# A change to a kernel

A Trainium2 kernel in raw Bass for eight cores. Each change is traced through the code before it is run; then its result is given, and at the end why.

## The inputs

From the reference program:

~~~python
kernel_name = 'mk_vit_tower_d1_tok_img512_r4_0fbce1'
~~~

The reference program's inputs, by name, type and shape, before any split over the cores:

~~~text
x: float32 [16, 128, 60, 108]
L0_tok_W: float32 [128, 6272]
L0_tok_b: float32 [128]
L0_attn_qkv_w: float32 [384, 128]
L0_attn_qkv_b: float32 [384]
L0_attn_out_w: float32 [128, 128]
L0_attn_out_b: float32 [128]
L0_ffn_ln1_g: float32 [128]
L0_ffn_ln1_b: float32 [128]
L0_ffn_Wq: float32 [128, 128]
L0_ffn_bq: float32 [128]
L0_ffn_Wk: float32 [128, 128]
L0_ffn_bk: float32 [128]
L0_ffn_Wv: float32 [128, 128]
L0_ffn_bv: float32 [128]
L0_ffn_Wo: float32 [128, 128]
L0_ffn_bo: float32 [128]
L0_ffn_gate_W: float32 [128, 8]
L0_ffn_gate_b: float32 [8]
L0_ffn_W1: float32 [8, 128, 512]
L0_ffn_b1: float32 [8, 512]
L0_ffn_W2: float32 [8, 512, 128]
L0_ffn_b2: float32 [8, 128]
~~~

## The kernel

This version passes the check below. Parts that the changes do not touch are left out, as marked.

~~~python
from contextlib import ExitStack
import numpy as np
import concourse.bass as bass
from concourse import mybir
F32 = mybir.dt.float32
F32R = mybir.dt.float32r
BF16 = mybir.dt.bfloat16
I32 = mybir.dt.int32
ALU = mybir.AluOpType
ACT = mybir.ActivationFunctionType
AX = mybir.AxisListType
CORES = 8
B_ALL, C, HI, WI = 16, 128, 60, 108
B = B_ALL // CORES
KH, STRIDE, PAD = 7, 3, 3
HO, WO = (HI + 2 * PAD - KH) // STRIDE + 1, (WI + 2 * PAD - KH) // STRIDE + 1
TAPS = KH * KH
L = HO * WO
HL = L // 2
H, HD = 8, C // 8
KB = 120
NB = L // KB
HB = NB // 2
GH = 4
NG = H // GH
# ... lines 26 to 35 stand in the diff
EPS = 1e-5
SCALE = 1.0 / float(HD) ** 0.5
SLOTS = KB
TILES = (L + E * (SLOTS - 1)) // SLOTS
GROUPS = ((0, 4), (4, 3), (7, 3), (10, 3))
assert GROUPS[-1][0] + GROUPS[-1][1] == TILES
GW = GROUPS[0][1] * SLOTS
# ... lines 43 to 47 left out
CHUNKS = (((0, 11), (11, 10), (21, 10)), ((27, 11), (38, 11), (49, 11)))
FIRST_ROW = (-PAD, STRIDE * HROWS - PAD)
CH = len(CHUNKS[0])
# ... lines 51 to 62 stand in the diff
MAX0_AT, MAX0_TAPS = 52, 38
ROWS_AFTER = 6
def unit(u):
    return u // NG % B, u // (NG * B), u % NG
# ... lines 67 to 92 stand in the diff
            step, _, hf = name.partition(".")
# ... lines 94 to 96 left out
        at = (u - 2 * n) * STEPS + s
        if -STEPS <= at < 4 * STEPS:
            yield i, l, at
def unit_stacked(u):
    return ((1, 0), (0, 1), (1, 1))[u // 2]
def chain_no(i, l):
    return l * B + i
# ... lines 104 to 118 left out
DVE_AT = (
# ... lines 120 to 125 left out
    {"add.0": (-3, 1), "centre.0": (-1, 1), "add.1": (2, 1), "centre.1": (3, 0), "split.0": (5, 1),
     "split.1": (6, 0), "choose": (8, 1), "place": (9, 1), "assign": (10, 0), "into.0": (10, 1),
# ... lines 128 to 137 stand in the diff
     "moved.2": (19, 1), "moved.3": (20, 1)},
    {"inverse.0": (-1, 1), "tokens.0": (2, 0), "inverse.1": (4, 1), "tokens.1": (5, 1), "exp": (8, 1),
     "moved.0": (11, 0), "load.0": (11, 1), "slots.0": (11, 1), "slots.1": (12, 0), "load.1": (12, 1),
     "load.2": (14, 1), "load.3": (14, 1), "moved.1": (15, 1), "moved.2": (19, 1), "moved.3": (22, 0),
# ... lines 142 to 151 stand in the diff
PICK_AT = 8
# ... lines 153 to 160 left out
def beside(table, u, s, place):
    for i, l, at in chains(u, s):
        for name, where in table[l + (l == ATT and i == B - 1)].items():
            if where == (at, place):
# ... lines 165 to 185 stand in the diff
        for half in range(2):
            use(f"conv{i}.{half}", "CV")
    for t in range(2 * TAPS):
        for step, n in first_chain(t):
# ... lines 190 to 199 stand in the diff
                use(name)
    for u in range(UNITS):
        for qh in range(2):
# ... lines 203 to 205 left out
    for u in range(UNITS + 4):
        for s in range(STEPS):
            for place in range(2):
                for step, n, i, l in beside(PE_AT, u, s, place):
# ... lines 210 to 216 stand in the diff
    return table
USES = slot_uses()
def slot(name):
    return USES[name][0]
def filled(name):
# ... lines 222 to 229 stand in the diff
    "q1": [C, C], "k1": [C, C], "v1": [C, C], "bv1": [KB, C], "o0": [C, NG, C], "o1": [C, NG, C],
    "gate_w": [C, E], "gate_b": [KB, NB, E], "key": [KB, NB, E], "b1": [C, E * FB], "b2": [1, E * C],
    "ones": [C, C], "earlier": [KB, KB], "steps": [KB, E, NB], "first": [KB, E, E], "last": [1, E, E],
# ... lines 233 to 239 stand in the diff
    with ExitStack() as ctx:
        def sb(name, shape, dt=F32):
            return ctx.enter_context(nc.sbuf_tensor(name, shape, dt))
        def psum(name, shape):
            return ctx.enter_context(nc.psum_tensor(name, shape, F32))
        def sem(name):
            return ctx.enter_context(nc.semaphore(name))
        def halves(ap):
# ... lines 248 to 268 stand in the diff
        expert = [sb(f"expert{i}", [1, TILES], I32) for i in range(B)]
# ... lines 270 to 277 stand in the diff
        row_parts = sb("row_parts", [KB, 2, NB, C], F32R)
        with ExitStack() as early:
            def sb_conv(name, shape, dt=F32):
                return early.enter_context(nc.sbuf_tensor(name, shape, dt, side="right"))
# ... lines 282 to 284 left out
            x_parts = sb_conv("x_parts", [C, 2, 2, XSIZE], F32R)
# ... lines 286 to 298 stand in the diff
        P = [halves(t[0:KB, :]) for t in P_all]
        w2_tile = [t[:, 0:FF].rearrange("p (f n) -> p f n", f=FB) for t in P_all[0:2]]
# ... lines 301 to 310 left out
        def raw_and_parts(m, hf, c):
            row0, rows = CHUNKS[hf][c]
# ... lines 313 to 327 stand in the diff
        w_high, w_split = sem("w_high"), sem("w_split")
        consts_loaded, late_loaded, cleared = sem("consts_loaded"), sem("late_loaded"), sem("cleared")
        raw_in = [sem(f"raw_in{n}") for n in range(len(raw_buffers))]
        x_high, x_split = sem("x_high"), sem("x_split")
        full = {s: sem(f"{s}_full") for s in BANKS}
# ... lines 333 to 342 stand in the diff
        gate_step, gate_exp = sem("gate_step"), sem("gate_exp")
        rows_high, rows_split = sem("rows_high"), sem("rows_split")
        w1_picked, w2_picked = sem("w1_picked"), sem("w2_picked")
        into_ready, back_ready, moved_back = sem("into_ready"), sem("back_ready"), sem("moved_back")
        out_high, out_split = sem("out_high"), sem("out_split")
        weighted_out, y_ready, stored = sem("weighted_out"), sem("y_ready"), sem("stored")
# ... lines 349 to 367 stand in the diff
            def load_rows(m, hf, c):
                row0, rows = CHUNKS[hf][c]
                n = (m * 2 + hf) * CH + c
                if n > 2:
                    sp.wait_ge(x_split, n - 1)
# ... lines 373 to 379 left out
            def load_late(experts):
                for e in experts:
                    sp.dma_start(w1[:, e, :], consts["w1"][:, e, :]).then_inc(late_loaded, 16)
                    sp.dma_start(w2[:, FB * e:FB * (e + 1), :], consts["w2"][:, FB * e:FB * (e + 1), :]).then_inc(late_loaded, 16)
# ... lines 384 to 389 left out
            for name in LOADS:
                sp.dma_start(K[name][:], consts[name]).then_inc(consts_loaded, 16)
            for m, hf in ((0, 1), (1, 0), (1, 1)):
# ... lines 393 to 401 stand in the diff
                sp.dma_start(out[i], y[i][:]).then_inc(stored, 16)
            sp.wait_ge(stored, B * 16)
        @block.tensor
        def _(pe):
            def mm(out_ap, lhsT, rhs, start=True, stop=True, **kw):
                return nc.tensor.matmul(out_ap, lhsT, rhs, start=start, stop=stop, skip_group_check=True, **kw)
            def free(use):
                pe.wait_ge(read[slot(use)], before(use))
# ... lines 410 to 451 left out
            def out_half(l, i, hf):
# ... lines 453 to 457 left out
                for g in range(NG):
                    last = mm(half(use), K[f"o{a}"][:, g, :], on[g][:, cols(hf)], start=(g == 0), stop=(g == NG - 1))
# ... lines 460 to 509 stand in the diff
                pe.wait_ge(tok_ready, i * 2 + hf + 1)
                free(use)
# ... lines 512 to 560 left out
            def down(i, t):
# ... lines 562 to 570 left out
                last.then_inc(full[slot(use)], 1)
            def bring_back(i, t):
                n = i * TILES + t
                pe.wait_ge(out_split, n + 1)
# ... lines 575 to 581 stand in the diff
                                  start=(t == 0 and part == 0), stop=(t == TILES - 1 and part == 1))
                last.then_inc(moved_back, 1)
            pe.wait_ge(cleared, CLEARED)
# ... lines 585 to 588 left out
            for t in range(2 * TAPS):
                conv_tap(1, t // TAPS, t % TAPS)
                for step, hf in first_chain(t):
# ... lines 592 to 595 left out
                    else:
# ... lines 597 to 606 stand in the diff
                        out_half(l, i, n)
                    elif step == "mean":
# ... lines 609 to 619 left out
                    elif step in ("slots", "weights"):
# ... lines 621 to 648 stand in the diff
                        stage(*tile_at(g - lag))
# ... lines 650 to 652 left out
        def _(act):
# ... lines 654 to 667 left out
            def evacuate(i, name, hf):
# ... lines 669 to 671 left out
                nc.scalar.activation(qk[:, z, cols(hf)], half(use), ACT.Identity, bias=vec(f"{name}1")).then_inc(read[slot(use)], 1)
            def high(i, a, hf):
                c = chain_no(i, a)
                if a == 0:
                    act.wait_ge(rope_ready, (2 * i + hf + 1) * 2)
# ... lines 677 to 703 stand in the diff
                k = u * 2 + qh
# ... lines 705 to 707 left out
                nc.scalar.activation(sums[:], sums[:], ACT.Exp, scale=-1.0).then_inc(inverse_ready, 1)
# ... lines 709 to 749 left out
            nc.scalar.activation(minus[:], K["ident"][0:KB, 0:KB], ACT.Copy, scale=-1.0).then_inc(minus_ready, 1)
            evac_conv(0, 0)
            evac_conv(0, 1)
            for hf in range(2):
# ... lines 754 to 767 stand in the diff
                for t in group_tiles(g):
                    picked[i, t] = nc.scalar.value_load(expert[i][:, t:t + 1], min_val=0, max_val=E - 1)
            def chain_steps(u, s, place):
                for step, n, i, l in beside(ACT_AT, u, s, place):
                    if step == "inverse":
                        inverse_deviation(l, i, n)
                    elif step in PIECES:
# ... lines 775 to 782 stand in the diff
                        gate_exps(i)
# ... lines 784 to 789 left out
                    elif step == "load":
# ... lines 791 to 818 stand in the diff
                    hidden(*tile_at(g))
# ... lines 820 to 824 left out
        def _(dve):
# ... lines 826 to 853 left out
            def turn(i, name, hf):
# ... lines 855 to 866 left out
                if turned:
                    for part in (name[0], name):
                        use = f"{part}0.{i}.{hf}"
                        dve.wait_ge(read[slot(use)], filled(use))
                    nc.vector.tensor_tensor(qk[:, z, cols(hf)], xc[:, cols(hf)], sq[:, cols(hf)], ALU.add).then_inc(rope_ready, 1)
# ... lines 872 to 878 stand in the diff
                                        K[f"bv{l}"][:, :].rearrange("p (h d) -> p h d", d=HD).unsqueeze(1).to_broadcast([KB, HB, H, HD]),
# ... lines 880 to 897 stand in the diff
                hold(dve)
                nc.vector.stream_shuffle(sums[:], o_sb[:], [HD + r % HD for r in range(32)]).then_inc(sums_ready, 1)
# ... lines 900 to 952 left out
                nc.vector.tensor_tensor(share, tiles.unsqueeze(1).to_broadcast([KB, E, E]), K["first"][:], ALU.mult).then_inc(gate_step, 1)
# ... lines 954 to 968 left out
                nc.vector.tensor_tensor(share[0:1], tiles[0:1].unsqueeze(1).to_broadcast([1, E, E]), K["last"][:], ALU.mult).then_inc(gate_step, 1)
# ... lines 970 to 988 left out
            def into_slots(i, g):
# ... lines 990 to 992 left out
                    dve.wait_ge(full["CV"], filled(use))
# ... lines 994 to 1001 stand in the diff
                if t == 0:
                    dve.wait_ge(read["CV"], filled(f"slots.1.{i}"))
                if n >= 3:
                    dve.wait_ge(moved_back, n - 2)
                nc.vector.tensor_scalar(back[n % 3][:], slot_line[i], K["slot_no"][:, t:t + 1], None, ALU.is_equal).then_inc(back_ready, 1)
# ... lines 1007 to 1049 left out
            def chain_steps(u, s, place):
                for step, n, i, l in beside(DVE_AT, u, s, place):
# ... lines 1052 to 1068 left out
                        assign_tiles(i)
                    elif step == "diagonal":
# ... lines 1071 to 1088 stand in the diff
                if tile_at(g):
# ... lines 1090 to 1098 left out
        def _(pool):
            for hf in range(2):
                for part in range(2):
                    t = x_part(hf, part).bitcast(F32)
                    pad, inner = ((slice(0, PAD), slice(PAD, XROWS)), (slice(XROWS - 1, XROWS), slice(0, XROWS - 1)))[hf]
                    nc.gpsimd.memset(t[:, pad, :, :], 0.0).then_inc(cleared, 1)
# ... lines 1105 to 1145 stand in the diff
                if p >= 0:
                    pool.wait_ge(full["CV"], filled(f"out{p // B + 1}.{p % B}.{qh}"))
                hold(pool)
                nc.gpsimd.tensor_tensor(on[u % NG][:, cols(qh)], o_sb[:], sums[:], ALU.mult).then_inc(on_ready, 1)
# ... lines 1150 to 1153 left out
            ones(0)
# ... lines 1155 to 1164 stand in the diff
            def chain_steps(u, s):
                for where in range(2):
# ... lines 1167 to 1174 stand in the diff
                n = i * TILES + t
# ... lines 1176 to 1179 left out
                if n >= 2:
                    use = f"up{(n - 2) // TILES}.{(n - 2) % TILES}"
                    pool.wait_ge(full[slot(use)], filled(use))
                    hold(pool)
# ... lines 1184 to 1191 stand in the diff
                    if s == NB + 2:
# ... lines 1193 to 1207 left out
def layouts(p):
# ... lines 1209 to 1218 left out
    def rows(v):
        return np.broadcast_to(v, (KB, C))
    def const(shape, values):
        return np.broadcast_to(np.asarray(values, np.float32), shape)
# ... lines 1223 to 1228 left out
    consts = {
# ... lines 1230 to 1240 left out
        "ones": const((C, C), 1.0), "earlier": np.triu(np.ones((KB, KB), np.float32), 1),
# ... lines 1242 to 1248 stand in the diff
def kernel(**inputs):
# ... lines 1250 to 1263 left out
~~~

## The check

Each version is built for the chip and then run in the instruction-level simulator with its race detector on. The run must end, and the outputs must be finite and agree with the reference within bounds. A version can fail by a data race, a semaphore race, a deadlock, NaN or inf, wrong values, a read of memory that it has not written, or a refusal by the build. The simulator fills memory that was never written with NaN and refuses most reads of bytes that still belong to an earlier tile.

## Change 1, to the kernel above

~~~diff
--- before.py
+++ after.py
@@ -26,10 +26,9 @@
 ATT = 2
 UNITS = ATT * B * NG
 STEPS = 2 * NB
-PAIRS = GH * NB
-MAXIMA = 2 * PAIRS
-HEAD_MAXIMA = 2 * NB
-RING = 6
+GP = GH // 2
+MAXIMA = GP * NB * 2
+RING = 3
 NP = 4
 E, FF = 8, 4 * C
 FB = FF // C
@@ -51,12 +50,14 @@
 RAW_ROWS = 11
 W_CHUNKS = ((0, 8), (8, 16), (16, 24), (24, 32), (32, 40), (40, TAPS))
 BIG_TAPS = 40
-TERMS = ((0, 0), (0, 1), (1, 0), (1, 1), (0, 2), (2, 0))
-FIRST_LOW = 4
+TERMS = ((0, 0), (0, 1), (1, 0))
 SROWS = HD * len(TERMS)
-MAXROW = C - 3
-STACK_IN = 16 * len(TERMS)
-PART_STEPS = 5
+MAX_PARTS = 2
+TROWS = C // 2
+KROWS = SROWS + MAX_PARTS
+STACK_IN = 2 * 16 * len(TERMS)
+ROWS_IN = 16 * GH
+PIECE = HL // 2
 PIECES = ("q", "qp", "k", "kp", "v")
 FIRST_AT = {"mean.0": 4, "mean.1": 5, "var.0": 11, "var.1": 12} | {
     f"{name}.{hf}": 18 + len(PIECES) * hf + n for hf in range(2) for n, name in enumerate(PIECES)}
@@ -67,26 +68,24 @@
 def first_max(t):
     lo, hi = (min(max(0, at - MAX0_AT), MAX0_TAPS) for at in (t, t + 1))
     return range(lo * MAXIMA // MAX0_TAPS, hi * MAXIMA // MAX0_TAPS)
-AHEAD = (0, 0, 0, 0, 0, 0, 2, 0)
-MAX_STEPS = ((0, 10), (1, 9))
-def first_heads(t):
-    ready = {j: next(tap for tap in range(2 * TAPS) if HEAD_MAXIMA * (j + 1) - 1 in first_max(tap)) + ROWS_AFTER for j in range(GH)}
-    return [j for j in range(GH) if min(ready[j], 2 * TAPS) == t]
+ROWS0_AT = MAX0_AT + MAX0_TAPS + ROWS_AFTER
+EVEN_STEPS, ODD_STEPS, ROWS_LAG = (0, 9), (9, 19), 1
+def max_steps(v):
+    if v == 1:
+        return 0, 9
+    start, end = ODD_STEPS if v % 2 else EVEN_STEPS
+    base = (v - 1 - v % 2) * STEPS
+    return base + start, base + end
 def next_max(u, s):
-    if u + 1 >= UNITS:
-        return range(0), range(0)
-    start, steps = MAX_STEPS[u % 2]
-    n = MAXIMA - AHEAD[u]
-    lo, hi = min(max(s - start, 0), steps), min(max(s + 1 - start, 0), steps)
-    return range(AHEAD[u] if s == 0 else 0), range(AHEAD[u] + lo * n // steps, AHEAD[u] + hi * n // steps)
-def heads_of(*maxima):
-    return [n // HEAD_MAXIMA for some in maxima for n in some if n % HEAD_MAXIMA == HEAD_MAXIMA - 1]
-def heads_in(u, s):
-    if s == 0 and u == 0:
-        return 0, range(0)
-    if s == 0:
-        return u, heads_of(*next_max(u - 1, STEPS - 1))
-    return u + 1, heads_of(*next_max(u, s - 1))
+    at, found = u * STEPS + s, []
+    for v in range(1, UNITS):
+        start, end = max_steps(v)
+        if start <= at < end:
+            lo, hi = ((at + d - start) * MAXIMA // (end - start) for d in range(2))
+            found += [(v, n) for n in range(lo, hi)]
+    return found
+def rows_at(u, s):
+    return [v for v in range(1, UNITS) if max_steps(v)[1] - 1 + ROWS_LAG == u * STEPS + s]
 def first_chain(t):
     for name, at in FIRST_AT.items():
         if at == t:
@@ -128,10 +127,9 @@
      "diagonal.0": (11, 0), "into.1": (13, 0), "into.2": (15, 1), "into.3": (19, 0), "diagonal.1": (23, 0)},
 )
 ACT_AT = (
-    {"inverse.0": (2, 0), "inverse.1": (3, 0), "high.0": (5, 1), "middle.0": (7, 0), "high.1": (8, 1),
-     "middle.1": (9, 1)},
-    {"inverse.0": (0, 0), "q.0": (1, 0), "k.0": (2, 0), "high.0": (2, 1), "middle.0": (4, 0),
-     "inverse.1": (5, 0), "q.1": (7, 0), "k.1": (8, 0), "high.1": (8, 1), "middle.1": (9, 0)},
+    {"inverse.0": (2, 0), "inverse.1": (3, 0), "high.0": (5, 1), "high.1": (8, 1)},
+    {"inverse.0": (0, 0), "q.0": (1, 0), "k.0": (2, 0), "high.0": (2, 1),
+     "inverse.1": (5, 0), "q.1": (7, 0), "k.1": (8, 0), "high.1": (8, 1)},
     {"inverse.0": (0, 0), "tokens.0": (3, 1), "inverse.1": (5, 0), "tokens.1": (6, 0), "exp": (10, 1),
      "slots.0": (14, 0), "load.0": (14, 1), "slots.1": (15, 0), "load.1": (15, 1), "weights.0": (16, 0),
      "load.2": (16, 1), "weights.1": (17, 0), "load.3": (17, 1), "moved.0": (18, 0), "moved.1": (19, 0),
@@ -142,10 +140,8 @@
      "weights.0": (24, 0), "weights.1": (25, 1)},
 )
 POOL_AT = (
-    {"normalise.0": (2, 1), "normalise.1": (3, 0), "rest.0": (6, 0), "low.0": (7, 0), "rest.1": (8, 1),
-     "low.1": (9, 1)},
-    {"normalise.0": (0, 0), "rest.0": (2, 1), "low.0": (4, 0), "normalise.1": (5, 1), "rest.1": (8, 1),
-     "low.1": (9, 1)},
+    {"normalise.0": (2, 1), "normalise.1": (3, 0), "low.0": (6, 0), "low.1": (8, 1)},
+    {"normalise.0": (0, 0), "low.0": (2, 1), "normalise.1": (5, 1), "low.1": (8, 1)},
     {"normalise.0": (0, 1), "normalise.1": (5, 1)},
     {"normalise.0": (-1, 1), "normalise.1": (5, 1)},
 )
@@ -165,21 +161,18 @@
                 step, _, number = name.partition(".")
                 yield step, int(number or 0), i, l
 GATE_STEPS, HOT_STEP, SLOT_STEP, EXPERT_STEP, SPREAD_STEP = 22, 6, 15, 20, 21
-def row_uses(u, heads):
-    return [f"rows{u}.{j}.{hf}" for j in heads for hf in range(2)]
 def step_uses(u, s):
-    ahead, more = ([f"max{u + 1}.{n}" for n in some] for some in next_max(u, s))
-    rows = row_uses(*heads_in(u, s))
-    order = ahead + (rows if s == 0 else [])
-    for j in range(GH):
-        order += [f"s{u}.{s}.{j}"] + more[j:j + 1]
-    return order + more[GH:] + (rows if s else [])
+    some = [f"max{v}.{n}" for v, n in next_max(u, s)]
+    order = []
+    for pp in range(GP):
+        order += [f"s{u}.{s}.{pp}"] + some[pp:pp + 1]
+    return order + some[GP:] + [f"rows{v}" for v in rows_at(u, s)]
 def slot_uses():
     table, used, ring = {}, {}, 0
     def use(name, at=None):
         nonlocal ring
         if at is None:
-            at, ring = f"T{ring % RING}", ring + 1
+            at, ring = f"D{ring % RING}", ring + 1
         table[name] = (at, used.get(at, 0))
         used[at] = used.get(at, 0) + 1
     for i in range(B):
@@ -190,10 +183,8 @@
             use(f"{step}0.0.{n}")
         for n in first_max(t):
             use(f"max0.{n}")
-        for name in row_uses(0, first_heads(t)):
-            use(name)
-    for name in row_uses(0, first_heads(2 * TAPS)):
-        use(name)
+        if t == ROWS0_AT:
+            use("rows0")
     for u in range(UNITS):
         for s in range(STEPS):
             for name in step_uses(u, s):
@@ -210,7 +201,6 @@
                     use(names.get(step, step + "{l}.{i}.{n}").format(n=n, i=i, l=l), "CV")
     for i in range(B):
         use(f"acc{i}", "T4")
-        table.setdefault("ring_end", ("T5", used["T5"]))
         for t in range(TILES):
             use(f"up{i}.{t}", f"T{t % 2}")
             use(f"down{i}.{t}", f"T{2 + t % 2}")
@@ -222,8 +212,10 @@
     return USES[name][1] + 1
 def before(name):
     return USES[name][1]
-def pair_no(u, s, pair):
-    return (u * STEPS + s) * 2 + pair
+def pair_no(u, s, pp):
+    return (u * STEPS + s) * GP + pp
+def unit_pairs(g):
+    return range(GP * g, GP * (g + 1))
 LOADS = {
     "vecs": [C, 12], "mean_w": [C, C], "q0": [C, C], "qp0": [C, C], "k0": [C, C], "kp0": [C, C], "v0": [C, C],
     "cos": [C, L], "sin": [C, L], "bv0": [KB, C], "ident": [C, C],
@@ -233,7 +225,7 @@
     "tile_no": [1, TILES, E], "slot_no": [KB, TILES],
 }
 LATE_EXPERTS = (range(0, 3), range(3, 6), range(6, E))
-LATE = {"w1": [C, E, FF], "w2": [C, E * FB, C], "iota": [KB, TILES * SLOTS]}
+LATE = {"w1": [C, E, FF], "w2": [C, E * FB, C], "iota": [KB, GW]}
 VEC = {n: k for k, n in enumerate(
     ["conv_b", "q0", "qp0", "k0", "kp0", "q1", "k1", "o0", "o1", "ln_g", "ln_b", "eps"])}
 def build(nc, x, w_conv, consts, out):
@@ -248,21 +240,24 @@
             return ap.rearrange("p (a b) -> p a b", a=2)
         def cols(hf):
             return slice(hf * HL, (hf + 1) * HL)
-        ring = psum("ring", [128, RING, 512])
-        BANKS = {f"T{n}": ring[:, n:n + 1, :] for n in range(RING)}
+        ring = psum("ring", [128, 2 * RING, 512])
+        BANKS = {f"D{n}": ring[:, 2 * n:2 * n + 2, :] for n in range(RING)}
+        BANKS |= {f"T{n}": ring[:, n:n + 1, :] for n in range(2 * RING)}
         BANKS |= {"O": psum("O", [128, 1, 512]), "CV": psum("CV", [128, 1, 512])}
         results = ring[:, 4:6, 0:HL]
         def bank(use):
             return BANKS[slot(use)][:, 0, :]
         def half(use):
             return BANKS[slot(use)][:, 0, 0:HL]
+        def both(use):
+            return BANKS[slot(use)][:, :, 0:HL]
         K = {name: sb(name, shape) for name, shape in LOADS.items()}
         qk = sb("qk", [C, 2, L])
         hc = [sb(f"hc{i}", [C, L]) for i in range(B)]
         nx = [sb(f"nx{i}", [C, L]) for i in range(B)]
         xc, sq = sb("xc", [C, L]), sb("sq", [C, L])
-        rm = [sb(f"rm{n}", [KB, PAIRS, 2]) for n in range(2)]
-        rmp, minus = sb("rmp", [KB, PAIRS, C - SROWS], BF16), sb("minus", [KB, KB], BF16)
+        rm = [sb(f"rm{n}", [KB, GH, NB, 2]) for n in range(2)]
+        rmp, minus = sb("rmp", [KB, NB, GH, MAX_PARTS], F32R), sb("minus", [KB, KB], F32R)
         gt, gs = sb("gt", [KB, 6, NB, E]), sb("gs", [KB, 6, NB])
         gx, tiles_of = sb("gx", [KB, 2, E * E]), sb("tiles_of", [KB, 3, E])
         ends, chosen = sb("ends", [1, TILES, E]), sb("chosen", [1, TILES])
@@ -270,8 +265,12 @@
         with ExitStack() as early:
             def sb_early(name, shape, dt=F32):
                 return early.enter_context(nc.sbuf_tensor(name, shape, dt))
-            big = sb_early("big", [C, 2 * H * L], BF16)
-            parts = sb_early("parts", [C, 6, L], BF16)
+            w_staged = sb_early("w_staged", [C, BIG_TAPS * C])
+        with ExitStack() as early:
+            def sb_early(name, shape, dt=F32):
+                return early.enter_context(nc.sbuf_tensor(name, shape, dt))
+            big = sb_early("big", [C, H // 2, 2, L], F32R)
+            parts = sb_early("parts", [C, 4, L], F32R)
             v_first = sb_early("v_first", [KB, NB * H * 32])
         into = [sb(f"into{n}", [KB, NB, GW], F32R) for n in range(2)]
         back = [sb(f"back{n}", [SLOTS, L], F32R) for n in range(3)]
@@ -286,13 +285,14 @@
         def sb_late(name, shape, dt=F32):
             return ctx.enter_context(nc.sbuf_tensor(name, shape, dt, side="right"))
         w1, w2 = sb_late("w1", [C, E, FF]), sb_late("w2", [C, E * FB, C])
-        stack_second = sb_late("stack_second", [C, 2 * H * L], BF16)
+        stack_second = sb_late("stack_second", [C, H // 2, 2, L], F32R)
+        max_line = sb_late("max_line", [GH * MAX_PARTS, L], F32R)
         P_all = [sb_late(f"P{n}", [C, 2 * HL]) for n in range(NP)]
         v_second = sb_late("v_second", [KB, NB * H * 32])
         on = [sb_late(f"on{g}", [C, L]) for g in range(NG)]
         o_sb, sums = sb_late("o_sb", [C, HL]), sb_late("sums", [C, HL])
         h1, tok = ([sb_late(f"{name}{i}", [C, L]) for i in range(B)] for name in ("h1", "tok"))
-        iota = sb_late("iota", [KB, TILES * SLOTS])
+        iota = sb_late("iota", [KB, GW])
         sorted_tok = [sb_late(f"sorted_tok{i}", [C, TILES * SLOTS]) for i in range(B)]
         w1_tile, b2_tile = sb_late("w1_tile", [C, 2, FF]), sb_late("b2_tile", [1, 2, C])
         moved = [sb_late(f"moved{n}", [SLOTS, 2, C], F32R) for n in range(2)]
@@ -313,15 +313,14 @@
             n, r = (m * 2 + hf) * CH + c, row0 - FIRST_ROW[hf]
             src = raw_buffers[raw_use(n)[0]][:, 0:rows, :].rearrange("p r (w s) -> p r s w", s=STRIDE)
             return src, *(x_part(hf, part)[:, r:r + rows, :, 1:1 + WI // STRIDE] for part in range(2))
-        stack = [t[:, :].rearrange("p (s h n) -> p s h n", h=H, s=2) for t in (big, stack_second)]
+        stack = [big, stack_second]
         V = [t[:, :].rearrange("p (b h d) -> p b h d", h=H, d=32) for t in (v_first, v_second)]
-        bigf = big[:, :].bitcast(F32)
-        w_raw = [bigf[:, 0:BIG_TAPS * C], qk[:, :, :].rearrange("p a b -> p (a b)")[:, 0:(TAPS - BIG_TAPS) * C]]
+        w_raw = [w_staged[:, :], qk[:, :, :].rearrange("p a b -> p (a b)")[:, 0:(TAPS - BIG_TAPS) * C]]
         diagonal, slot_line = qk[0:KB, 0, :], [qk[0:KB, 1, :], nx[0][0:KB, :]]
         weight_line = [K["cos"], K["sin"]]
         y = hc
         def part_of(n, hf):
-            return parts[:, n:n + 4:3, cols(hf)]
+            return parts[:, n:n + 3:2, cols(hf)]
         def vec(name):
             return K["vecs"][:, VEC[name]:VEC[name] + 1]
         w_in = [sem(f"w_in{c}") for c in range(len(W_CHUNKS))]
@@ -333,10 +332,11 @@
         read = {s: sem(f"{s}_read") for s in BANKS}
         sq_ready, log_ready, rstd_ready, n_ready = sem("sq_ready"), sem("log_ready"), sem("rstd_ready"), sem("n_ready")
         rope_ready = sem("rope_ready")
-        high_ready, rest_ready, mid_ready, low_ready = (sem(f"{n}_ready") for n in ("high", "rest", "mid", "low"))
+        high_ready, low_ready = sem("high_ready"), sem("low_ready")
         ones_ready = sem("ones_ready")
-        stacked = [sem(f"stacked{h}") for h in range(H)]
+        stacked = [sem(f"stacked{p}") for p in range(H // 2)]
         maxima_ready, rowmax_part, minus_ready = sem("maxima_ready"), sem("rowmax_part"), sem("minus_ready")
+        rows_in = sem("rows_in")
         pv_done = sem("pv_done")
         sums_ready, sums_log, inverse_ready, on_ready = sem("sums_ready"), sem("sums_log"), sem("inverse_ready"), sem("on_ready")
         tok_ready = sem("tok_ready")
@@ -349,19 +349,27 @@
         held = {nc.vector.engine: sem("held_vector"), nc.gpsimd.engine: sem("held_gpsimd")}
         ALL_CONSTS = 16 * len(LOADS)
         X_CLEARED = 3 * 2 * 2
-        CLEARED = X_CLEARED + 2
+        CLEARED = X_CLEARED + 1
         LATE_LOADED = 16 * (2 * E + 1)
         def hold(eng):
             eng.sem_inc(held[eng.engine], 1)
         def stack_heads(sp, i, a):
-            c = chain_no(i, a)
-            sp.wait_ge(mid_ready, 2 * (c + 1))
+            if a == 0:
+                sp.wait_ge(ones_ready, i + 1)
+            sp.wait_ge(low_ready, 2 * (chain_no(i, a) + 1))
             for h in range(H):
+                p, row = h // 2, TROWS * (h % 2)
                 for r, (qp, kp) in enumerate(TERMS):
-                    if h == 0 and r == FIRST_LOW:
-                        sp.wait_ge(low_ready, 2 * (c + 1))
-                    sp.dma_start(stack[i][HD * r:HD * (r + 1), :, h, :],
-                                 parts[HD * h:HD * (h + 1), qp:4 + kp:3 + kp - qp, :]).then_inc(stacked[h], 16)
+                    sp.dma_start(stack[i][row + HD * r:row + HD * (r + 1), p, :, :].bitcast(F32),
+                                 parts[HD * h:HD * (h + 1), qp:3 + kp:2 + kp - qp, :].bitcast(F32)).then_inc(stacked[p], 16)
+        def stack_maxima(sp, u):
+            i, a, g = unit(u)
+            use = f"rows{u}"
+            sp.wait_ge(read[slot(use)], filled(use))
+            for j in range(GH):
+                row = TROWS * (j % 2) + SROWS
+                sp.dma_start(stack[i][row:row + MAX_PARTS, GP * g + j // 2, 0, :].bitcast(F32),
+                             max_line[MAX_PARTS * j:MAX_PARTS * (j + 1), :].bitcast(F32)).then_inc(rows_in, 16)
         block = ctx.enter_context(nc.Block())
         @block.sync
         def _(sp):
@@ -393,9 +401,12 @@
                 for c in range(CH):
                     load_rows(m, hf, c)
             stack_heads(sp, 0, 0)
-            for u in range(0, UNITS - 2, 2):
-                stack_heads(sp, *unit_stacked(u))
-                load_late(LATE_EXPERTS[u // 2])
+            for u in range(0, UNITS, 2):
+                stack_maxima(sp, u)
+                stack_maxima(sp, u + 1)
+                if u < UNITS - 2:
+                    stack_heads(sp, *unit_stacked(u))
+                    load_late(LATE_EXPERTS[u // 2])
             sp.dma_start(iota[:], consts["iota"]).then_inc(late_loaded, 16)
             for i in range(B):
                 sp.wait_ge(y_ready, i + 1)
@@ -460,50 +471,53 @@
                 last.then_inc(full["CV"], 1)
             def maxima(u, n):
                 i, a, g = unit(u)
-                pair, hf = divmod(n, 2)
-                h, qb = GH * g + pair // NB, pair % NB
-                use = f"max{u}.{n}"
-                if n % HEAD_MAXIMA == 0:
-                    pe.wait_ge(stacked[h], (chain_no(i, a) + 1) * STACK_IN)
-                free(use)
-                mm(half(use)[0:KB, :], stack[i][0:SROWS, 0, h, qb * KB:(qb + 1) * KB],
-                   stack[i][0:SROWS, 1, h, cols(hf)]).then_inc(full[slot(use)], 1)
-            def max_rows(u, j):
-                if (u, j) == (0, 0):
+                pp, qb, hf = n // (2 * NB), n // 2 % NB, n % 2
+                p, use = GP * g + pp, f"max{u}.{n}"
+                if n % (2 * NB) == 0:
+                    pe.wait_ge(stacked[p], (chain_no(i, a) + 1) * STACK_IN)
+                free(use)
+                for r in range(2):
+                    rows = slice(TROWS * r, TROWS * r + SROWS)
+                    last = mm(both(use)[0:KB, r, :], stack[i][rows, p, 0, qb * KB:(qb + 1) * KB],
+                              stack[i][rows, p, 1, cols(hf)], tile_position=(TROWS * r, 0))
+                last.then_inc(full[slot(use)], 1)
+            def max_rows(u):
+                if u == 0:
                     pe.wait_ge(minus_ready, 1)
-                pe.wait_ge(rowmax_part, (u * GH + j + 1) * PART_STEPS)
-                for hf in range(2):
-                    use = f"rows{u}.{j}.{hf}"
-                    free(use)
-                    for b in range(HB):
-                        last = mm(bank(use)[SROWS:C, b * KB:(b + 1) * KB], rmp[:, j * NB + HB * hf + b, :], minus[:],
-                                  tile_position=(0, SROWS))
-                    last.then_inc(full[slot(use)], 1)
-            def scores(u, s, j):
+                pe.wait_ge(rowmax_part, (u + 1) * MAX_PARTS)
+                use = f"rows{u}"
+                free(use)
+                for b in range(NB):
+                    last = mm(both(use)[0:GH * MAX_PARTS, b // HB, b % HB * KB:(b % HB + 1) * KB],
+                              rmp[:, b, :, :].rearrange("p j n -> p (j n)"), minus[:])
+                last.then_inc(full[slot(use)], 1)
+            def scores(u, s, pp):
                 i, a, g = unit(u)
                 qh, kb = divmod(s, NB)
-                use, h = f"s{u}.{s}.{j}", GH * g + j
-                if s == 0:
-                    pe.wait_ge(ones_ready, i + 1)
-                    for name in row_uses(u, [j]):
-                        pe.wait_ge(read[slot(name)], filled(name))
-                free(use)
-                mm(half(use)[0:KB, :], stack[i][:, 1, h, kb * KB:(kb + 1) * KB],
-                   stack[i][:, 0, h, cols(qh)]).then_inc(full[slot(use)], 1)
-            def weighted(u, s):
+                use, p = f"s{u}.{s}.{pp}", GP * g + pp
+                if s == 0 and pp == 0:
+                    pe.wait_ge(rows_in, (u + 1) * ROWS_IN)
+                free(use)
+                for r in range(2):
+                    rows = slice(TROWS * r, TROWS * r + KROWS)
+                    last = mm(both(use)[0:KB, r, :], stack[i][rows, p, 1, kb * KB:(kb + 1) * KB],
+                              stack[i][rows, p, 0, cols(qh)], tile_position=(TROWS * r, 0))
+                last.then_inc(full[slot(use)], 1)
+            def weighted(u, s, piece):
                 i, a, g = unit(u)
                 qh, kb = divmod(s, NB)
                 use = f"o{u}.{qh}"
-                if kb == 0:
+                if kb == 0 and piece == 0:
                     free(use)
+                for pp in range(GP) if piece == 0 else ():
+                    prob = f"s{u}.{s}.{pp}"
+                    pe.wait_ge(read[slot(prob)], filled(prob))
+                at = slice(PIECE * piece, PIECE * (piece + 1))
                 for j in range(GH):
-                    prob = f"s{u}.{s}.{j}"
-                    pe.wait_ge(read[slot(prob)], filled(prob))
-                for j in range(GH):
-                    last = mm(BANKS["O"][32 * j:32 * (j + 1), 0, 0:HL], V[i][:, kb, GH * g + j, :],
-                              P[pair_no(u, s, j // 2) % NP][:, j % 2, :], start=(kb == 0), stop=(kb == NB - 1),
+                    last = mm(BANKS["O"][32 * j:32 * (j + 1), 0, at], V[i][:, kb, GH * g + j, :],
+                              P[pair_no(u, s, j // 2) % NP][:, j % 2, at], start=(kb == 0 and piece == 0), stop=(kb == NB - 1),
                               tile_position=(0, 32 * j))
-                    if j % 2:
+                    if j % 2 and piece == 1:
                         last.then_inc(pv_done, 1)
             def token_rows(i, hf):
                 use = f"tokens.{hf}.{i}"
@@ -575,7 +589,6 @@
                 pe.wait_ge(back_ready, n + 1)
                 if t == 0:
                     free(f"acc{i}")
-                    free("ring_end")
                 for hf in range(2):
                     for part in range(2):
                         last = mm(results[:, hf, :], moved[n % 2][:, part, :], back[n % 3][:, cols(hf)],
@@ -597,10 +610,8 @@
                         project(0, 0, step, hf)
                 for n in first_max(t):
                     maxima(0, n)
-                for j in first_heads(t):
-                    max_rows(0, j)
-            for j in first_heads(2 * TAPS):
-                max_rows(0, j)
+                if t == ROWS0_AT:
+                    max_rows(0)
             def chain_steps(u, s, place):
                 for step, n, i, l in beside(PE_AT, u, s, place):
                     if step == "out":
@@ -621,28 +632,26 @@
                         line(i, step, n, SPREAD_STEP if step == "slots" else SPREAD_STEP + 1)
                     elif step == "move":
                         move(i, n)
+            def before_step(u, s, piece):
+                if (u, s) != (0, 0):
+                    weighted(*((u, s - 1) if s else (u - 1, STEPS - 1)), piece)
             for u in range(UNITS):
                 for s in range(STEPS):
-                    ahead, more = next_max(u, s)
-                    of, heads = heads_in(u, s)
-                    for n in ahead:
-                        maxima(u + 1, n)
-                    for j in heads if s == 0 else ():
-                        max_rows(of, j)
-                    for j in range(GH):
-                        scores(u, s, j)
-                        for n in more[j:j + 1]:
-                            maxima(u + 1, n)
-                        if j == 1:
+                    some = next_max(u, s)
+                    for pp in range(GP):
+                        scores(u, s, pp)
+                        for v, n in some[pp:pp + 1]:
+                            maxima(v, n)
+                        before_step(u, s, pp)
+                        if pp == 0:
                             chain_steps(u, s, 0)
-                    if (u, s) != (0, 0):
-                        weighted(*((u, s - 1) if s else (u - 1, STEPS - 1)))
-                    for n in more[GH:]:
-                        maxima(u + 1, n)
-                    for j in heads if s else ():
-                        max_rows(of, j)
+                    for v, n in some[GP:]:
+                        maxima(v, n)
+                    for v in rows_at(u, s):
+                        max_rows(v)
                     chain_steps(u, s, 1)
-            weighted(UNITS - 1, STEPS - 1)
+            for piece in range(2):
+                weighted(UNITS - 1, STEPS - 1, piece)
             for g in range(TAIL_STEPS + TILES + 2):
                 for lag, stage in enumerate((up, down, bring_back)):
                     if tile_at(g - lag):
@@ -677,27 +686,23 @@
                 else:
                     use = f"k1.{i}.{hf}"
                     act.wait_ge(read[slot(use)], filled(use))
-                for h in range(H) if hf == 0 else ():
-                    act.wait_ge(stacked[h], c * STACK_IN)
+                for p in range(H // 2) if hf == 0 else ():
+                    act.wait_ge(stacked[p], c * STACK_IN)
                 nc.scalar.activation(part_of(0, hf), qk[:, :, cols(hf)], ACT.Copy).then_inc(high_ready, 1)
-            def middle(i, a, hf):
-                act.wait_ge(rest_ready, 2 * chain_no(i, a) + hf + 1)
-                nc.scalar.activation(part_of(1, hf), qk[:, :, cols(hf)], ACT.Copy).then_inc(mid_ready, 1)
-            def rows(u, j):
-                i, a, g = unit(u)
-                for hf, use in enumerate(row_uses(u, [j])):
-                    act.wait_ge(full[slot(use)], filled(use))
-                    nc.scalar.activation(stack[i][SROWS:C, 0, GH * g + j, cols(hf)], half(use)[SROWS:C, :],
-                                         ACT.Copy).then_inc(read[slot(use)], 1)
-            def exps(u, s, j):
-                n, use = pair_no(u, s, j // 2), f"s{u}.{s}.{j}"
-                if n >= NP and j % 2 == 0:
+            def rows(u):
+                use = f"rows{u}"
+                act.wait_ge(rows_in, u * ROWS_IN)
+                act.wait_ge(full[slot(use)], filled(use))
+                nc.scalar.activation(halves(max_line[:, :]), both(use)[0:GH * MAX_PARTS], ACT.Copy).then_inc(read[slot(use)], 1)
+            def exps(u, s, pp):
+                n, use = pair_no(u, s, pp), f"s{u}.{s}.{pp}"
+                if n >= NP:
                     act.wait_ge(pv_done, n - (NP - 1))
                 act.wait_ge(full[slot(use)], filled(use))
-                nc.scalar.activation(P[n % NP][:, j % 2, :], half(use)[0:KB, :], ACT.Exp, scale=SCALE).then_inc(read[slot(use)], 1)
+                nc.scalar.activation(P[n % NP], both(use)[0:KB], ACT.Exp, scale=SCALE).then_inc(read[slot(use)], 1)
             def evac_out(u, qh):
                 k = u * 2 + qh
-                act.wait_ge(pv_done, (k + 1) * 2 * NB)
+                act.wait_ge(pv_done, (k + 1) * GP * NB)
                 act.wait_ge(on_ready, k)
                 nc.scalar.activation(o_sb[:], half(f"o{u}.{qh}"), ACT.Copy).then_inc(read["O"], 1)
             def invert_sums(u, qh):
@@ -754,14 +759,9 @@
                 inverse_deviation(0, 0, hf)
             for hf in range(2):
                 high(0, 0, hf)
-                middle(0, 0, hf)
             evac_conv(1, 0)
-            for t in range(2 * TAPS):
-                for j in first_heads(t):
-                    rows(0, j)
+            rows(0)
             evac_conv(1, 1)
-            for j in first_heads(2 * TAPS):
-                rows(0, j)
             picked = {}
             def load(i, g):
                 act.wait_ge(gate_step, i * GATE_STEPS + EXPERT_STEP)
@@ -775,8 +775,6 @@
                         evacuate(i, step, n)
                     elif step == "high":
                         high(i, l, n)
-                    elif step == "middle":
-                        middle(i, l, n)
                     elif step == "tokens":
                         tokens(i, n)
                     elif step == "exp":
@@ -791,28 +789,23 @@
                         load(i, n)
             for u in range(UNITS):
                 for s in range(STEPS):
-                    of, heads = heads_in(u, s)
-                    for j in heads if s == 0 else ():
-                        rows(of, j)
                     exps(u, s, 0)
-                    exps(u, s, 1)
                     if u and s == 1:
                         invert_sums(u - 1, 1)
                     if s == NB + 2:
                         invert_sums(u, 0)
                     chain_steps(u, s, 0)
-                    exps(u, s, 2)
-                    exps(u, s, 3)
+                    exps(u, s, 1)
                     if u and s == 0:
                         evac_out(u - 1, 1)
                     if s == NB:
                         evac_out(u, 0)
-                    for j in heads if s else ():
-                        rows(of, j)
+                    for v in rows_at(u, s):
+                        rows(v)
                     chain_steps(u, s, 1)
             evac_out(UNITS - 1, 1)
             invert_sums(UNITS - 1, 1)
-            act.wait_ge(pv_done, 2 * UNITS * STEPS)
+            act.wait_ge(pv_done, GP * UNITS * STEPS)
             pick_second(0, 0)
             for g in range(TAIL_STEPS + TILES):
                 if tile_at(g):
@@ -872,7 +865,7 @@
             def values(l, i, hf):
                 use = f"v{l}.{i}.{hf}"
                 if l:
-                    dve.wait_ge(pv_done, (i * NG + NG) * 2 * STEPS)
+                    dve.wait_ge(pv_done, (i * NG + NG) * GP * STEPS)
                 dve.wait_ge(full[slot(use)], filled(use))
                 nc.vector.tensor_tensor(V[i][:, HB * hf:HB * (hf + 1), :, 0:HD],
                                         bank(use)[0:KB, 0:HB * C].rearrange("p (b h d) -> p b h d", h=H, d=HD),
@@ -880,18 +873,18 @@
                                         ALU.add).then_inc(read[slot(use)], 1)
             def reduce_rows(u, n):
                 use = f"max{u}.{n}"
+                pp, qb, hf = n // (2 * NB), n // 2 % NB, n % 2
                 if n == 0 and u >= 2:
-                    dve.wait_ge(rowmax_part, (u - 1) * GH * PART_STEPS)
+                    dve.wait_ge(rowmax_part, (u - 1) * MAX_PARTS)
                 dve.wait_ge(full[slot(use)], filled(use))
-                nc.vector.tensor_reduce(rm[u % 2][:, n // 2, n % 2:n % 2 + 1], half(use)[0:KB, :], AX.X,
+                nc.vector.tensor_reduce(rm[u % 2][:, 2 * pp:2 * pp + 2, qb, hf:hf + 1], both(use)[0:KB], AX.X,
                                         ALU.max).then_inc(read[slot(use)], 1)
-                if n % HEAD_MAXIMA == HEAD_MAXIMA - 1:
-                    for m in range(n + 1 - HEAD_MAXIMA, n + 1):
+                if n == MAXIMA - 1:
+                    for m in range(MAXIMA):
                         use = f"max{u}.{m}"
-                        if m + RING > n:
+                        if all(slot(f"max{u}.{k}") != slot(use) for k in range(m + 1, MAXIMA)):
                             dve.wait_ge(read[slot(use)], filled(use))
-                    pairs = slice(n // HEAD_MAXIMA * NB, (n // HEAD_MAXIMA + 1) * NB)
-                    whole, other = (rm[u % 2][:, pairs, hf] for hf in range(2))
+                    whole, other = (rm[u % 2][:, :, :, hf] for hf in range(2))
                     nc.vector.tensor_tensor(whole, whole, other, ALU.max).then_inc(maxima_ready, 1)
             def spread_sums(u, qh):
                 dve.wait_ge(read["O"], filled(f"o{u}.{qh}"))
@@ -994,8 +987,8 @@
                 if n == 0:
                     dve.wait_ge(late_loaded, LATE_LOADED)
                 for b in range(NB):
-                    last = nc.vector.tensor_scalar(into[g % 2][:, b, 0:tiles * SLOTS], iota[:, t0 * SLOTS:(t0 + tiles) * SLOTS],
-                                                   gs[:, 4, b:b + 1], None, ALU.is_equal)
+                    last = nc.vector.tensor_scalar(into[g % 2][:, b, 0:tiles * SLOTS], iota[:, 0:tiles * SLOTS],
+                                                   gs[:, 4, b:b + 1], float(-t0 * SLOTS), ALU.subtract, ALU.is_equal)
                 last.then_inc(into_ready, 1)
             def back_from(i, t):
                 n = i * TILES + t
@@ -1071,18 +1064,16 @@
                         spread(i, n)
             for u in range(UNITS):
                 for s in range(STEPS):
-                    ahead, more = next_max(u, s)
-                    for n in ahead:
-                        reduce_rows(u + 1, n)
-                    for n in more[:2]:
-                        reduce_rows(u + 1, n)
+                    some = next_max(u, s)
+                    for v, n in some[:1]:
+                        reduce_rows(v, n)
                     if u and s == 1:
                         spread_sums(u - 1, 1)
                     if s == NB + 1:
                         spread_sums(u, 0)
                     chain_steps(u, s, 0)
-                    for n in more[2:]:
-                        reduce_rows(u + 1, n)
+                    for v, n in some[1:]:
+                        reduce_rows(v, n)
                     chain_steps(u, s, 1)
             spread_sums(UNITS - 1, 1)
             for g in range(TAIL_STEPS + TILES + 1):
@@ -1105,41 +1096,28 @@
                     nc.gpsimd.memset(t[:, inner, :, 0:1], 0.0).then_inc(cleared, 1)
                     nc.gpsimd.memset(t[:, inner, :, XCOLS - 1:XCOLS], 0.0).then_inc(cleared, 1)
             nc.gpsimd.memset(v_first[:], 1.0).then_inc(cleared, 1)
-            nc.gpsimd.memset(rmp[:], 0.0).then_inc(cleared, 1)
             def ones(i):
-                nc.gpsimd.memset(stack[i][SROWS:C, 1, :, :], 1.0).then_inc(ones_ready, 1)
-                pool.wait_ge(ones_ready, i + 1)
+                nc.gpsimd.memset(stack[i][:, :, 1, :].bitcast(F32), 1.0).then_inc(ones_ready, 1)
+            def row_max_parts(u):
+                pool.wait_ge(maxima_ready, u + 1)
+                if u:
+                    use = f"rows{u - 1}"
+                    pool.wait_ge(full[slot(use)], filled(use))
                 hold(pool)
-            def row_max_parts(u, j):
-                base = (u * GH + j) * PART_STEPS
-                pool.wait_ge(maxima_ready, u * GH + j + 1)
-                if u:
-                    for use in row_uses(u - 1, [j]):
-                        pool.wait_ge(full[slot(use)], filled(use))
+                whole = rm[u % 2][:, :, :, 0].rearrange("p j b -> p b j")
+                first, rest = (rmp[:, :, :, n] for n in range(MAX_PARTS))
+                nc.gpsimd.tensor_copy(first, whole).then_inc(rowmax_part, 1)
+                pool.wait_ge(rowmax_part, u * MAX_PARTS + 1)
                 hold(pool)
-                pairs = slice(j * NB, (j + 1) * NB)
-                whole = rm[u % 2][:, pairs, 0]
-                for n in range(3):
-                    part = rmp[:, pairs, MAXROW - SROWS + n]
-                    nc.gpsimd.tensor_copy(part, whole).then_inc(rowmax_part, 1)
-                    pool.wait_ge(rowmax_part, base + 2 * n + 1)
-                    hold(pool)
-                    if n < 2:
-                        nc.gpsimd.tensor_tensor(whole, whole, part, ALU.subtract).then_inc(rowmax_part, 1)
-                        pool.wait_ge(rowmax_part, base + 2 * n + 2)
-                        hold(pool)
+                nc.gpsimd.tensor_tensor(rest, whole, first.bitcast(F32), ALU.subtract).then_inc(rowmax_part, 1)
             def normalise(l, i, hf):
                 pool.wait_ge(rstd_ready, chain_no(i, l) * 2 + hf + 1)
                 hold(pool)
                 nc.gpsimd.tensor_tensor(nx[i][:, cols(hf)], xc[:, cols(hf)], sq[:, cols(hf)], ALU.mult).then_inc(n_ready, 1)
-            def rest(i, a, hf):
+            def low(i, a, hf):
                 pool.wait_ge(high_ready, 2 * chain_no(i, a) + hf + 1)
                 hold(pool)
-                nc.gpsimd.tensor_tensor(qk[:, :, cols(hf)], qk[:, :, cols(hf)], part_of(0, hf), ALU.subtract).then_inc(rest_ready, 1)
-            def low(i, a, hf):
-                pool.wait_ge(mid_ready, 2 * chain_no(i, a) + hf + 1)
-                hold(pool)
-                nc.gpsimd.tensor_tensor(part_of(2, hf), qk[:, :, cols(hf)], part_of(1, hf), ALU.subtract).then_inc(low_ready, 1)
+                nc.gpsimd.tensor_tensor(part_of(1, hf), qk[:, :, cols(hf)], part_of(0, hf).bitcast(F32), ALU.subtract).then_inc(low_ready, 1)
             def scale_out(u, qh):
                 k, p = u * 2 + qh, u // NG - 1
                 pool.wait_ge(inverse_ready, k + 1)
@@ -1155,10 +1133,8 @@
             normalise(0, 0, 0)
             normalise(0, 0, 1)
             for hf in range(2):
-                rest(0, 0, hf)
                 low(0, 0, hf)
-            for j in range(GH):
-                row_max_parts(0, j)
+            row_max_parts(0)
             pool.wait_ge(full["CV"], filled("conv1.1"))
             hold(pool)
             nc.gpsimd.memset(v_second[:], 1.0).then_inc(cleared, 1)
@@ -1167,8 +1143,6 @@
                     for step, n, i, l in beside(POOL_AT, u, s, where):
                         if step == "normalise":
                             normalise(l, i, n)
-                        elif step == "rest":
-                            rest(i, l, n)
                         elif step == "low":
                             low(i, l, n)
             def pick_weights(i, t):
@@ -1184,8 +1158,9 @@
                 nc.gpsimd.tensor_copy(w1_tile[:, n % 2:n % 2 + 1, :], w1[:, bass.ds(picked, 1), :]).then_inc(w1_picked, 1)
             for u in range(UNITS):
                 for s in range(STEPS):
-                    for j in heads_of(*next_max(u, s)):
-                        row_max_parts(u + 1, j)
+                    for v, n in next_max(u, s):
+                        if n == MAXIMA - 1:
+                            row_max_parts(v)
                     chain_steps(u, s)
                     if u and s == 1:
                         scale_out(u - 1, 1)
@@ -1242,7 +1217,7 @@
         "steps": const((KB, E, NB), SLOTS * np.arange(NB)), "first": const((KB, E, E), SLOTS * (e[None, :] < e[:, None])),
         "last": const((1, E, E), e[None, :] <= e[:, None]), "tile_no": const((1, TILES, E), np.arange(TILES)[:, None]),
         "slot_no": const((KB, TILES), np.arange(TILES)[None, :] * SLOTS + np.arange(KB)[:, None]),
-        "iota": const((KB, TILES * SLOTS), np.arange(TILES * SLOTS)),
+        "iota": const((KB, GW), np.arange(GW)),
     }
     w_conv = p["L0_tok_W"].reshape(C, C, TAPS).transpose(1, 2, 0)
     return w_conv, consts
~~~

### Trace

1. The diff in order.
   - Constants: `RING` 6 to 3, `TERMS` 6 to 3, `SROWS` 48, `TROWS` 64, `KROWS` 50, new maxima schedule and tables.
   - Slots: `D0..D2`, two banks each; `T0..T5` alias them; `ring_end` goes.
   - SBUF: `stack` and `parts` become F32R; `w_staged` sits under `big`; `max_line` is new on the right side; `iota` shrinks.
   - Semaphores: `rest_ready` and `mid_ready` go, `rows_in` comes, `stacked` per head pair, `CLEARED` minus one.
   - SP: `stack_maxima`. PE: two row tiles per pair, `weighted` in two pieces. ACT: `rows` writes `max_line`. DVE: two-bank reduce, new `into` compare. Pool: two max parts, wider `ones`.

2. Sizes. HO=20, WO=36, L=720, HL=360, NB=6, GP=2, MAXIMA=24. `big` is 4·2·720·4 = 23040 B, as before. `w_staged` is 20480 B, inside it. `parts` grows by 2880 B, `rmp` falls from 1536 to 192 B, `max_line` adds 2880 B and `iota` loses 13·120·4−1920 = 4320 B. Growth is small.

3. Part indices. `part_of(0)` is `0:3:2`, so 0 and 2; `part_of(1)` is `1:4:2`, so 1 and 3. In `stack_heads`, (0,0) selects 0,2; (0,1) is `0:4:3`, so 0,3; (1,0) is `1:3:1`, so 1,2. High·high, high·low and low·high are right. Each pair gets 2·3·16 = 96 = `STACK_IN`. The next chain's DMAs follow its `high`, which waits for `stacked[p]` at `c * STACK_IN`, so the count cannot fill early.

4. Are rows 48 and 49 written before `scores` reads `KROWS`=50 rows? The k side is covered by `ones`, now on all partitions, and `stack_heads` waits for `ones_ready` before overwriting rows 0..47. The q side comes from `stack_maxima`: rows 48..49 and 112..113, four DMAs of 16, equal to `ROWS_IN`=64. `scores` waits `(u + 1) * ROWS_IN`. `rows(u+1)` waits for that same value before refilling `max_line`, so two units never share the count in flight. The call `ones(1)` is in left-out lines.

5. Does SP order with ACT and PE close a cycle? `max_steps`: v=1 0..8, v=2 12..20, v=3 21..30, v=4 36..44, v=7 69..78. Rows fall at 9, 21, 31, 45, 79, before steps 12, 24, 36, 48, 84. SP does maxima 0 and 1, then heads (1,0), which need `low.1` at step 8; maxima 2 starts on PE at step 12. Maxima 4 start at 36, after heads (0,1), which follow rows 3 at 31. Maxima 6 start at 60, after rows 5 at 55. At step 8, `next_max` gives 21..23, so Pool's n==23 trigger fires before PE's step 9. No cycle appears.

6. Slot order. `step_uses` emits s.0, max, s.1, max, the rest, then rows; PE issues exactly that. In the prologue, chain uses, then maxima, then `rows0` at tap 52+38+6 = 96 < 98. Both sides match.

7. Row tiles. The two matmuls of a pair have row positions 0 and 64 and write `both(use)[0:KB, r, :]`, separate banks. The Trainium skill's PSUM page forbids different row tiles in one bank at once; here they never share one. `free(use)` precedes both.

8. `weighted`: piece 0 starts at kb=0 and clears the whole bank of each quadrant; piece 1 has start false. Could its first write add stale data? By the same page, `first_mm` clears all the bank's bits, and a later matmul overwrites where bits are clear. Columns 180..359 are therefore overwritten, then accumulated. Piece 1 alone increments `pv_done`, two per step, so `(k + 1) * GP * NB` = 12 fits, and `n - (NP - 1)` covers pair n−4.

9. With the ring now counted on `D0..D2`, `up0.0` on T0 waits for zero reads. Could D0 still be unread by ACT? The last uses are s7.10.1, s7.11.0 and s7.11.1, on three different slots since `next_max` gives nothing in unit 7. The `weighted` calls for steps 10 and 11 wait for those reads on PE before any `up`. That also covers banks 4 and 5 of `results`.

10. Reduce: `both(use)[0:KB]` [120,2,360] goes to [120,2,1]; each slot's last read is awaited before the combine. `rowmax_part` is 2 per unit; `rmp` is rewritten only after `rows{u-1}` is full, and every element is written, so the lost memset leaves no hole. `CLEARED` = 12+1 matches.

11. `into`: `iota - gs == -t0*SLOTS` means gs = iota + t0·120, the same test; GW=480 holds four tiles.

12. `max_line` lies on the right side, which the convolution tensors used. ACT `rows(0)` runs once `rows0` is full at tap 96, while tap 97 still reads `x_parts` and weights. Is that a race? Late offsets from the right end: w1 16384, w2 16384, `stack_second` 23040, so `max_line` spans 55808..58688. The convolution tensors declared before `x_parts` are in left-out lines 282 to 284. A split weight buffer would be 2·49·128·4 = 50176 B; two raw buffers would be 2·11·108·4 = 9504 B, ending at 59680. Under that reading the line lands in raw rows already split, or, in the other order, in weights of early taps already consumed by in-order PE matmuls. Without raw buffers there it would hit live `x_parts`. The printed lines do not prove either.

13. `low` only reads `qk`, where `rest` once wrote it; `low_ready` keeps one increment per half, so waits on it still order the next `qk` write. `ones(0)` covers memory under `w_staged`; its guard sits in left-out lines, and the old memset also overlapped staged taps.

14. Forecast: counts, slots, bits and orders agree throughout. The riskiest access is ACT's write of `max_line` before the last convolution tap; a likely layout closes it through PE order, an unlikely one would make it a data race. A pass is expected.

Verdict before the run: it passes the check (chance of passing: 66 in 100).

### Result

The version passed the check. It also gave the right result on a Trainium2 chip.

## Why change 1 passed

A near version failed with a data race:

~~~text
RaceCondition: Serialization hazard (Pool instruction with Q7 core 0 writing SBUF partitions 32-47 then Pool instruction with Q7 core 2 writing SBUF partitions 32-47): the earlier instruction is Pool instruction #18 and engine Pool is only synchronized with Pool instructions through #17 when the current instruction issues; two Q7 cores both reading, or both writing, the same 16 SBUF partitions at the same time can corrupt data and hang the Pool engine (seen on trn2 hardware). Make the Pool engine wait for the earlier instruction's completion before it issues the current one.
Earlier instruction:
[cut]
~~~

From that version to this one:

~~~diff
--- before.py
+++ after.py
@@ -1098,7 +1098,5 @@
             nc.gpsimd.memset(v_first[:], 1.0).then_inc(cleared, 1)
             def ones(i):
-                for row in (TROWS // 2, TROWS + TROWS // 2):
-                    last = nc.gpsimd.memset(stack[i][row:row + TROWS // 2, :, 1, :].bitcast(F32), 1.0)
-                last.then_inc(ones_ready, 1)
+                nc.gpsimd.memset(stack[i][:, :, 1, :].bitcast(F32), 1.0).then_inc(ones_ready, 1)
             def row_max_parts(u):
                 pool.wait_ge(maxima_ready, u + 1)
~~~

The easiest place to break was `ones`. The k side of each stack needs the value 1.0 on rows 48, 49, 112 and 113, and Pool has to write it. The near version did so with two memsets, at start partitions 32 and 96 (`TROWS // 2` and `TROWS + TROWS // 2`), and only the last carried `.then_inc(ones_ready, 1)`.

Q7 cores are counted from the start partition of the operand. The memset at 32 therefore gives partitions 32-47 to core 0. The message says the earlier Pool instruction wrote 32-47 with core 0 and the later one with core 2, and that Pool was synchronised only through the instruction before. Core 2 on 32-47 means an operand starting at partition 0. The names are cut from the message, but core 0 on 32-47 needs an operand starting at 32. The only such operand in the lines that differ is the memset at 32, and the version without it passes. The earlier instruction is therefore that memset, whose completion Pool had not waited for, and the later one is a Pool operation starting at 0.

The passing line `nc.gpsimd.memset(stack[i][:, :, 1, :].bitcast(F32), 1.0).then_inc(ones_ready, 1)` starts at 0 and spans 128 partitions. Each group of 16 then keeps the core that neighbouring operands starting at 0 give it. The message shows the counting: core 0 writes partitions 32-47 in one instruction and core 2 writes them in the other. The extra rows it fills do no harm: `stack_heads` waits for `ones_ready` before overwriting the head rows.

The trace in hindsight. The forecast was right, but the real risk was not traced: step 4 read the new memset only for written rows ("on all partitions"), never for which Q7 core writes which partitions beside its Pool neighbours.

Step 5 holds: its n==23 trigger at step 8 is that of v=1, and the maxima of v=7 end in step 78, before `rows7` at 79.

Step 12 rested on left-out declarations and a guessed layout; the result settles the `max_line` doubt for this build. Steps 4 and 13 left `ones(1)` and the guard of `ones(0)` to unseen lines; the detector raised nothing there.

To carry over. When a change alters the start partition of a Pool operand, work out which Q7 core then reads or writes each group of 16 partitions, and check that a wait or an explicit drain on Pool covers its completion before a later Pool instruction in which another core does the same (both reading, or both writing) to that group.
